# A change to a kernel

A Trainium2 kernel in raw Bass. Each change is traced through the code before it is run; then its result is given, and at the end why.

## The inputs

From the reference program:

~~~python
kernel_name = 'mk_adj_preln_d2_adj_r2_e2e5a5'
~~~

The reference program's inputs, by name, type and shape:

~~~text
x: float32 [32, 256, 128]
adj: float32 [256, 256]
L0_gnn_W1: float32 [128, 128]
L0_gnn_b1: float32 [128]
L0_gnn_W2: float32 [128, 128]
L0_gnn_b2: float32 [128]
L1_gnn_Wg0: float32 [128, 128]
L1_gnn_bg0: float32 [128]
L1_gnn_Wg1: float32 [128, 128]
L1_gnn_bg1: float32 [128]
L1_gnn_Wih: float32 [4, 512, 128]
L1_gnn_Whh: float32 [4, 512, 128]
L1_gnn_bih: float32 [4, 512]
L1_gnn_bhh: float32 [4, 512]
~~~

## The kernel

This version passes the check below. Parts that the changes do not touch are left out, as marked.

~~~python
from contextlib import ExitStack
import concourse.bass as bass
from concourse import mybir
F32 = mybir.dt.float32
BF16 = mybir.dt.bfloat16
ALU = mybir.AluOpType
ACT = mybir.ActivationFunctionType
AX = mybir.AxisListType
P = 128
TINY = 1e-30
E2_MIN = 1e-20
SEED = 1e-15
BIG = 1e15
MINOR_MIN = 1e-25
EPS = 1e-5
N_SKIP = 4
GATE = {"i": 0, "f": 1, "g": 2, "o": 3}
def gnn_kernel(nc, x, adj, W1, b1, W2, b2, Wg0, bg0, Wg1, bg1, Wih, Whh, bih, bhh, out):
    BATCH, N, D = x.shape
    NB = N // P
    K = N - 1
    WIDE_STEPS = P - 1
    CH = 16
    STEPS = N // 2
    ROWS = P // 2
    LANES = N // ROWS
    NCH = STEPS // CH
    WIDTH = (64, 128, 64)
    PTS = max(WIDTH)
    FINE = PTS // LANES
    SPAN = 4.0
    SWEEPS = len(WIDTH)
    CUTS = N // 16 - 1
    PAIRS = BATCH // 2
    GROUPS = BATCH // 4
    SLOTS = 4
    PHASE = {p: [(p, t, None) for t in range(p)] for p in range(2, N_SKIP + 1)}
    PHASE[1] = [(1, 0, 0), (1, 0, 1)]
    SETS = PAIRS // SLOTS
    UNITS = []
# ... lines 41 to 45 left out
    NU = len(UNITS)
    SUM_AT = (4, 70, 72, 138, 142)
    W3 = N // 3
    SIX = ((W3 + 1) // 2, W3 // 2)
    assert D == P and NB == 2
    with ExitStack() as ctx:
        def sb(name, shape, dt=F32):
            return ctx.enter_context(nc.sbuf_tensor(name, shape, dt))
        def sem(name):
            return ctx.enter_context(nc.semaphore(name))
        bank = [ctx.enter_context(nc.psum_tensor(f"bank{i}", [P, 512], F32)) for i in range(8)]
# ... lines 57 to 59 left out
        sel = sb("sel", [P, 2, 2, ROWS])
        fold = sb("fold", [P, 2, ROWS], BF16)
        dbh = sb("dbh", [P, STEPS]); neh = sb("neh", [P, STEPS]); e2mid = sb("e2mid", [P, 1])
        X = sb("X", [P, NB, BATCH, D])
        H = sb("H", [P, NB, BATCH, D])
        O = sb("O", [P, NB, BATCH, D])
# ... lines 66 to 69 left out
        Wl = sb("Wl", [P, 2, N_SKIP, 4, D])
        WlT = sb("WlT", [P, 2, N_SKIP, 4, D])
        adj_sb = sb("adj_sb", [P, NB, N]); adjT = sb("adjT", [P, NB, N])
# ... lines 73 to 76 left out
        A = sb("A", [P, NB, N]); V = sb("V", [P, NB, N]); tmp = sb("tmp", [P, NB, N])
# ... lines 78 to 80 left out
        NG = sb("NG", [P, N, 2]); RC = sb("RC", [P, N, 2]); sh = sb("sh", [P, N])
# ... lines 82 to 87 left out
        RT = sb("RT", [P, NB, N]); MT = sb("MT", [P, NB, N]); Rm = sb("Rm", [P, NB, N])
        o_rows = O[:].rearrange("p b a d -> p (b a d)").rearrange("p (r n) -> p r n", n=N)
        RVT, QT, Yn, IP = (o_rows[:, i:i + 2] for i in (24, 26, 28, 30))
        QTp = PmT
        dbc = sb("dbc", [P, N]); ne2 = sb("ne2", [P, N + 1])
        gl = sb("gl", [P, N]); gh = sb("gh", [P, N]); off = sb("off", [P, N]); bnd = sb("bnd", [P, 8])
        lam = sb("lam", [P, PTS]); pa = sb("pa", [P, PTS]); pm = sb("pm", [P, PTS]); pr = sb("pr", [P, PTS])
        sgn = sb("sgn", [P, CH + 1, PTS], BF16); chg = sb("chg", [P, CH, PTS], BF16)
        unit_row = ones[:, 0:PTS]
        shift_sum = sb("shift_sum", [P, PTS + 1])
        R = o_rows[:, 18:22].rearrange("p r n -> p (r n)").rearrange("p (b k j) -> p b k j", b=NB, j=2)
        poly = o_rows[:, 0:9].rearrange("p r (i w) -> p (r i) w", w=PTS)
        ind0, ind1 = (o_rows[:, i:i + 2].rearrange("p r n -> p (r n)") for i in (10, 12))
        down = o_rows[:, 14:15].rearrange("p r (i w) -> p (r i) w", w=PTS)
        mid = o_rows[:, 15:18].rearrange("p r (i w) -> p (r i) w", w=PTS)
        cnt = sb("cnt", [P, LANES]); lo = sb("lo", [P, LANES]); junk3 = sb("junk3", [P, LANES, 64]); lamj = sb("lamj", [P, 2])
        dl4, q4, r4, gam, delta, aa, bb, zl, zr = (o_rows[:, i:j] for i, j in (
            (0, 4), (4, 8), (8, 12), (12, 14), (14, 16), (16, 18), (18, 20), (20, 22), (22, 24)))
        gmin = sb("gmin", [P, 2]); z = sb("z", [P, 2, N]); ssq = sb("ssq", [P, 2]); zn = sb("zn", [P, 2]); rn = sb("rn", [P, 2])
        nn4 = o_rows[:, 12:16]
        SEGS = 4 * (N // CH)
        uv = o_rows[:, 16:25].rearrange("p r n -> p (r n)")[:, 0:SEGS * 2 * (CH + 2)].rearrange("p (c e i) -> p c e i", e=2, i=CH + 2)
# ... lines 110 to 113 left out
        lead = pm_flat[:, 2 * SEGS:4 * SEGS].rearrange("p (q c e) -> p q c e", q=4, e=2)
        segm = pm_flat[:, 4 * SEGS:5 * SEGS]
        prod = sb("prod", [P, 4, 2, 2]); lmag = sb("lmag", [P, 4, 2]); lmax = sb("lmax", [P, 4])
        rec = Wl[:].rearrange("p i k g d -> p (i k g d)")[:, 2048:2048 + 4 * (N // CH) * (CH + 1)].rearrange("p (q c i) -> p q c i", q=4, i=CH + 1)
        nbs = drow
        Zk, U, UT = Gs, A, V
        cut = {n: sb(f"cut_{n}", [P, 2, CUTS]) for n in ("e", "sg", "t", "a", "b", "g", "ok", "st", "w")}
        b16 = sb("b16", [P, 2, 16]); b32 = sb("b32", [P, 2, 8]); b64 = sb("b64", [P, 2, 4]); b128 = sb("b128", [P, 2, 2])
        pick = sb("pick", [P, 2, 8]); sig = sb("sig", [P, 2]); s1 = sb("s1", [P, 2]); s2 = sb("s2", [P, 2])
        w_rows = Wl[:].rearrange("p i k g d -> p (i k g d)").rearrange("p (r n) -> p r n", n=512)
        aggs, hid = w_rows[:, 0:2], w_rows[:, 2:4]
        b2bc = sb("b2bc", [P, D]); bg0m = sb("bg0m", [P, NB, D]); bg1m = sb("bg1m", [P, N])
        bg1row = sb("bg1row", [1, D])
        third = Wl[:].rearrange("p i k g d -> p (i k g d)")[:, 0:2 * 3 * 2 * SLOTS * W3].rearrange("p (e t a w) -> p e t a w", e=2, t=3, a=2 * SLOTS)
        HT = O[:].rearrange("p b a d -> p (b a d)").rearrange("p (a n) -> p a n", n=N)
# ... lines 129 to 131 left out
        S = {n: sem(n) for n in """x_in adj_in w_in b_in lw_in consts dve_link colsum deg_rdy root0 diag_rdy drow_rdy lap_rdy
            lt_rdy adjT_rdy adjT_cp wlt_ps wlt_cp biases
            x_ready xrow_ready sig_ready root_ready g1_ready y_part y01_ready y0_ready y1_ready half_ready pb_ready p_ready c_ready
            xm_ready ym_ready vt_ready v_ready kc_ready ncp_ready sy_ready yb_ready t_ready s_ready prow_ready cx_ready gq_ready w_ready z_ready add0 add1 upd0 upd1 s_hist d0_ready seed_rdy half_upd
            ln_sum ln_mean ln_var ln_root ln_rstd ln_shift ln_norm
            wy_act wy_pool wy_pe poly_half sgn_ready chg_ready sweep_ps sweep_used ends_in ends_ps down_cp loc_in loc_ps sgn_carry
            z_norm z_root z_signed zt_ps zt_cp u_ps u_cp
            hT_ps hT_cp hw_ps hw_cp l0_agg l0_hids l1_y_ps l1_z_ps l0_o l0_os l0_y l0_x ln2_stats ln2_root ln2_norm ln2_relu
            l1_agg l1_aggs l1_y l1_ys l1_agg2 l1_agg2s l1_z l1_zs bgm_ps
            third_rdy gate_ps gate_act cell_rdy tanh_rdy h_rdy ig_rdy tr_ps out_add out_dma""".split()}
        block = ctx.enter_context(nc.Block())
        def halves(t):
            return t.rearrange("p (b n) -> p b n", b=NB)
        def window(c, p, t, part):
            if part is not None:
                return HT[:, 2 * c + part:2 * c + part + 1, :]
            if p == 2:
                return HT[:, 2 * c:2 * c + 2, t * P:(t + 1) * P]
            if p == 3:
                q = c % SLOTS
                return third[:, c // SLOTS % 2, t, 2 * q:2 * q + 2, :]
            o = (t % 2) * P
            return HT[:, 2 * c:2 * c + 2, o + t // 2:o + P:2]
        def sixth(rows, t, s):
            r, i = (3 * s + t) % 2, (3 * s + t) // 2
            return HT[:, rows, r * P + i:r * P + i + 3 * (SIX[s] - 1) + 1:3]
        def gate_at(p, q, i):
            n = 256 if p == 1 else 2 * (N // p)
            if p == 4:
                return bank[2 * q][:, n * i:n * (i + 1)]
            return bank[2 * q + i // 2][:, 256 * (i % 2):256 * (i % 2) + n]
        @block.sync
        def _(sp):
            sp.dma_start(adj_sb[:], adj.rearrange("(b p) n -> p b n", p=P)).then_inc(S["adj_in"], 16)
            xv = x.rearrange("a (p b) d -> p b a d", b=NB)
            for b in range(NB):
# ... lines 168 to 170 left out
            for i, w in enumerate((Wih, Whh)):
                sp.dma_start(Wl[:, i], w.rearrange("k (g p) d -> p k g d", p=P)).then_inc(S["lw_in"], 16)
            with nc.allow_non_contiguous_dma(reason="bias columns"):
                for i, w in enumerate((b1, bg1)):
# ... lines 175 to 241 left out
                g.tensor_tensor(V[:, bs, k], x, vt[:, bs], ALU.subtract).then_inc(S["v_ready"], 1)
# ... lines 243 to 245 left out
            def wy(i):
                act, me = S["wy_act"], S["wy_pool"]
                if i == 0:
                    pool.wait_ge(act, 1)
                    pool.wait_ge(S["v_ready"], K)
                    for b in range(NB):
                        ins = g.tensor_tensor(Vh[:, b], V[:, b], sc[:], ALU.mult)
                    ins.then_inc(me, 1)
                elif i == 1:
                    pool.wait_ge(act, 2)
                    g.affine_select(out=Pm[:], in_=Gs[:], compare_op=ALU.is_gt, fill=0.0, base=0,
                                    pattern=[[-P, NB], [1, N]], channel_multiplier=-1).then_inc(me, 1)
                elif i == 2:
                    pool.wait_ge(act, 4)
                    g.tensor_tensor(RT[:], ident[:], PmT[:], ALU.subtract).then_inc(me, 1)
                    g.tensor_tensor(MT[:], ident[:], PmT[:], ALU.add).then_inc(me, 1)
                elif i < 17 and i % 2 == 1:
                    r = (i - 3) // 2
                    pool.wait_ge(act, 5 + 3 * r)
                    g.tensor_tensor(IP[:], ident[:], Pm[:], ALU.add).then_inc(me, 1)
                elif i == 18:
                    pool.wait_ge(act, 27)
                    g.tensor_tensor(Yn[:], Yn[:], ident[:], ALU.add).then_inc(me, 1)
                    pool.wait_ge(me, 12)
                    g.tensor_tensor(Yn[:], Yn[:], ident[:], ALU.add).then_inc(me, 1)
                elif i == 21:
                    pool.wait_ge(act, 30)
                    g.tensor_tensor(QTp[:].rearrange("p b (r i) -> p b i r", r=2), QT[:].rearrange("p b (i r) -> p b i r", r=2),
                                    ident[:].rearrange("p b (i r) -> p b i r", r=2), ALU.add).then_inc(me, 1)
# ... lines 275 to 287 left out
        def _(act):
# ... lines 289 to 332 left out
            act.wait_ge(S["c_ready"], K)
            a(sc[:], RC[:, :, 1], ACT.Sqrt, scale=-1.0).then_inc(S["wy_act"], 1)
            def evac(dst, src, scale=1.0):
                a(dst[:], halves(bank[src][:]), ACT.Copy, scale=scale).then_inc(S["wy_act"], 1)
            def wy(i):
                if 1 <= i <= 21:
                    act.wait_ge(S["wy_pe"], i)
                if i == 1:
                    evac(Gs, 1); evac(VT, 2)
                elif i == 2:
                    evac(PmT, 1)
                elif 3 <= i <= 16:
                    if i % 2 == 1:
                        act.wait_ge(S["wy_pool"], 4 + (i - 3) // 2)
                        evac(Pm, 1); evac(PmT, 2)
                    else:
                        evac(RT, 3)
                elif i == 17:
                    evac(Rm, 1)
                elif i == 18:
                    evac(Yn, 2, -1.0)
                elif i == 19:
                    evac(RT, 1)
                elif i == 20:
                    evac(RVT, 2)
                elif i == 21:
                    evac(QT, 1, -1.0)
            for s in range(SWEEPS):
                w = WIDTH[s]
                for c in range(NCH):
                    u = s * NCH + c
                    for h in range(2):
                        act.wait_ge(S["poly_half"], 2 * u + h + 1)
                        if u:
                            act.wait_ge(S["chg_ready"], 2 * u + h - 1)
                        o = 8 * h
                        a(sgn[:, o + 1:o + 9, 0:w], poly[:, o + 2:o + 10, 0:w], ACT.Sign).then_inc(S["sgn_ready"], 1)
                    act.wait_ge(S["chg_ready"], 2 * u + 1)
                    if c + 1 < NCH:
                        a(sgn[:, 0, 0:w], poly[:, CH + 1, 0:w], ACT.Sign).then_inc(S["sgn_carry"], 1)
                    else:
                        a(sgn[:, 0], unit_row, ACT.Sign).then_inc(S["sgn_carry"], 1)
                    if 1 <= u <= 21:
                        wy(u)
                    if 22 <= u < 24:
                        for q in range(4):
                            act.wait_ge(S["wlt_ps"], 4 * (u - 22) + q + 1)
                            a(WlT[:, u - 22, q], bank[4 + q % 2][:].rearrange("p (g d) -> p g d", g=4), ACT.Copy).then_inc(S["wlt_cp"], 1)
                act.wait_ge(S["ends_ps"], s + 1)
                a(down[:, :, 0:w], bank[6][:, 0:2 * w].rearrange("p (i w) -> p i w", w=w), ACT.Copy).then_inc(S["down_cp"], 1)
            for c in range(PAIRS + 1):
                if c < PAIRS:
                    act.wait_ge(S["hT_ps"], c + 1)
                    if c >= 2:
                        act.wait_ge(S["hw_ps"], c - 1)
                    a(aggs[:, c % 2], bank[2 + c % 2][:], ACT.Copy).then_inc(S["hT_cp"], 1)
                if c >= 1:
                    e = c - 1
                    act.wait_ge(S["hw_ps"], e + 1)
                    a(H[:, :, 2 * e:2 * e + 2].rearrange("p b a d -> p a b d"), bank[4 + e % 2][:].rearrange("p (a b d) -> p a b d", a=2, b=NB),
                      ACT.Copy).then_inc(S["hw_cp"], 1)
            act.wait_ge(S["z_norm"], 1)
            a(zn[:], ssq[:], ACT.Sqrt).then_inc(S["z_root"], 1)
            act.wait_ge(S["zt_ps"], 1)
            a(Zk[:], halves(bank[1][:]), ACT.Copy).then_inc(S["zt_cp"], 1)
            act.wait_ge(S["u_ps"], 1)
            a(U[:], halves(bank[2][:]), ACT.Copy).then_inc(S["u_cp"], 1)
            act.wait_ge(S["u_ps"], 2)
            a(UT[:], halves(bank[3][:]), ACT.Copy).then_inc(S["u_cp"], 1)
            for c in range(PAIRS + 5):
                if c < PAIRS:
# ... lines 404 to 446 left out
        def _(pe):
            mm = nc.tensor.matmul
            idf = ident[:, 0, 0:P]
            def mm256(dst, L, R):
                for m in range(NB):
                    for b in range(NB):
                        last = mm(bank[dst][:, m * N:(m + 1) * N], L[:, b, m * P:(m + 1) * P], R[:, b, :], start=(b == 0), stop=(b == 1))
                return last
            def tr256(dst, src):
                for b in range(NB):
                    for j in range(NB):
                        last = nc.tensor.transpose(bank[dst][:, j * N + b * P:j * N + (b + 1) * P], src[:, b, j * P:(j + 1) * P], idf)
                return last
# ... lines 460 to 507 left out
            def wy(i):
                act, pool, me = S["wy_act"], S["wy_pool"], S["wy_pe"]
                if i == 1:
                    pe.wait_ge(pool, 1)
                    mm256(1, Vh, Vh)
                    tr256(2, Vh).then_inc(me, 1)
                elif i == 2:
                    pe.wait_ge(act, 3)
                    pe.wait_ge(pool, 2)
                    tr256(1, Pm).then_inc(me, 1)
                elif i <= 16:
                    r = (i - 3) // 2
                    if i % 2 == 1:
                        pe.wait_ge(act, 4 + 3 * r)
                        mm256(1, PmT, Pm)
                        mm256(2, Pm, PmT).then_inc(me, 1)
                    else:
                        pe.wait_ge(act, 6 + 3 * r)
                        pe.wait_ge(pool, 5 + r)
                        mm256(3, IP, RT).then_inc(me, 1)
                elif i == 17:
                    pe.wait_ge(act, 25)
                    tr256(1, RT).then_inc(me, 1)
                elif i == 18:
                    pe.wait_ge(act, 26)
                    mm256(2, MT, Rm).then_inc(me, 1)
                elif i == 19:
                    pe.wait_ge(pool, 13)
                    mm256(1, Yn, RT).then_inc(me, 1)
                elif i == 20:
                    pe.wait_ge(act, 28)
                    mm256(2, RT, VT).then_inc(me, 1)
                elif i == 21:
                    pe.wait_ge(act, 29)
                    mm256(1, RVT, VT).then_inc(me, 1)
            for s in range(SWEEPS):
                w = WIDTH[s]
                for c in range(NCH):
                    u = s * NCH + c
                    if 1 <= u <= 21:
                        wy(u)
                    if 22 <= u < 24:
                        for q in range(4):
                            if u == 22 and q == 0:
                                pe.wait_ge(S["lw_in"], 32)
                            m = 4 * (u - 22) + q
                            if m >= 2:
                                pe.wait_ge(S["wlt_cp"], m - 1)
                            for gt in range(4):
                                last = nc.tensor.transpose(bank[4 + q % 2][:, gt * P:(gt + 1) * P], Wl[:, u - 22, q, gt], idf)
                            last.then_inc(S["wlt_ps"], 1)
                    if c == 0 and s:
                        pe.wait_ge(S["sweep_used"], s)
                    for h in range(2):
                        pe.wait_ge(S["chg_ready"], 2 * u + h + 1)
                        n = 512 // w
                        for o in range(8 * h, 8 * h + 8, n):
                            last = mm(bank[0][:], fold[:].rearrange("p a r -> p (a r)"), chg[:, o:o + n, 0:w], start=(c == 0 and o == 0), stop=(c == NCH - 1 and o == 16 - n))
                        last.then_inc(S["sweep_ps"], 1)
                pe.wait_ge(S["ends_in"], s + 1)
                for o in range(2):
                    last = mm(bank[6 + o][:, 0:2 * w], sel[:, o].rearrange("p a r -> p (a r)"), poly[:, 0:2, 0:w], start=True, stop=True)
                last.then_inc(S["ends_ps"], 1)
                if s == 0:
                    pe.wait_ge(S["loc_in"], 1)
                    for j in range(LANES):
                        mm(bank[7][:, j * P:j * P + w + 1], ind0[0:ROWS, j * P:(j + 1) * P], shift_sum[0:ROWS, 0:w + 1], start=True, stop=True)
                        last = mm(bank[7][:, j * P + w + 1:j * P + w + 2], ind1[0:ROWS, j * P:(j + 1) * P], ones[0:ROWS, 0:1], start=True, stop=True)
                    last.then_inc(S["loc_ps"], 1)
            pe.wait_ge(S["ln_norm"], NB * BATCH)
            pe.wait_ge(S["wy_act"], 30)
            pe.wait_ge(S["wlt_cp"], 8)
            pe.wait_ge(S["w_in"], 64)
            for c in range(PAIRS + 1):
# ... lines 582 to 597 left out
            pe.wait_ge(S["b_in"], 16 * 7)
            pe.wait_ge(S["down_cp"], SWEEPS)
            mm(bank[6][:, 0:D], ones[0:1, :], bias_row[:, 0, :], start=True, stop=True)
            for b in range(NB):
# ... lines 602 to 616 left out
            def aggregate(dst, c, M):
                for a_ in range(2):
                    for b in range(NB):
                        last = mm(bank[dst][:, a_ * N:(a_ + 1) * N], H[:, b, 2 * c + a_, :], M[:, b, :], start=(b == 0), stop=(b == 1))
                return last
# ... lines 622 to 673 left out
            def give_back(c, dst):
                for a_ in range(2):
                    for b in range(NB):
                        last = nc.tensor.transpose(bank[dst][:, (b * 2 + a_) * P:(b * 2 + a_ + 1) * P], HT[:, 2 * c + a_, b * P:(b + 1) * P], idf)
                last.then_inc(S["tr_ps"], 1)
# ... lines 679 to 708 left out
        def _(dve):
            v = nc.vector
            n_link = [0]
            def link(ins):
                n_link[0] += 1
                ins.then_inc(S["dve_link"], 1)
                dve.wait_ge(S["dve_link"], n_link[0])
            def mark(ins):
                n_link[0] += 1
                return ins.then_inc(S["dve_link"], 1)
# ... lines 719 to 848 left out
            def changes(n, w):
                dve.wait_ge(S["sgn_ready"], n + 1)
                if n % 2 == 0 and n:
                    dve.wait_ge(S["sgn_carry"], n // 2)
                if n >= 2:
                    dve.wait_ge(S["sweep_ps"], n - 1)
                o = 8 * (n % 2)
                tt(chg[:, o:o + 8, 0:w], sgn[:, o + 1:o + 9, 0:w], sgn[:, o:o + 8, 0:w], ALU.mult).then_inc(S["chg_ready"], 1)
            for s in range(SWEEPS):
                w = WIDTH[s]
                if s == 0:
                    link(ts(lam[:, 0:w], grid[:], step, bnd[:, 3:4], ALU.mult, ALU.add))
                else:
                    f = w // LANES
                    link(ts(step, step, 1.0 / f, None, ALU.mult))
                    for j in range(LANES):
                        ins = ts(lam[:, j * f:(j + 1) * f], fine[:, 0:f], step, lo[:, j:j + 1], ALU.mult, ALU.add)
                    link(ins)
                    dve.wait_ge(S["sgn_ready"], 2 * s * NCH)
                v.memset(poly[:, 0], 0.0)
                link(v.memset(poly[:, 1], 1.0))
                for c in range(NCH):
                    u = s * NCH + c
                    for i in range(CH):
                        k = CH * c + i
                        if u and i % 8 == 0:
                            dve.wait_ge(S["sgn_ready"], 2 * u - 1 + i // 8)
                        if u and i == 8:
                            dve.wait_ge(S["sgn_carry"], u)
                        if i % 8 == 4 and (c or i > 8):
                            changes(2 * u + i // 8 - 1, w)
                        link(stt(out=pa[:, 0:w], in0=lam[:, 0:w], scalar=dbh[:, k:k + 1], in1=poly[:, i + 1, 0:w], op0=ALU.subtract, op1=ALU.mult))
                        ins = stt(out=poly[:, i + 2, 0:w], in0=poly[:, i, 0:w], scalar=neh[:, k:k + 1], in1=pa[:, 0:w], op0=ALU.mult, op1=ALU.add)
                        if i % 8 < 7:
                            link(ins)
                        else:
                            ins.then_inc(S["poly_half"], 1)
                            dve.wait_ge(S["poly_half"], 2 * u + i // 8 + 1)
                    if c % 2 == 0:
                        link(v.tensor_copy(poly[:, 0:2, 0:w], poly[:, CH:CH + 2, 0:w]))
                        continue
                    x0, x1 = poly[:, CH, 0:w], poly[:, CH + 1, 0:w]
                    stt(out=pm[:, 0:w], in0=x0, scalar=-1.0, in1=x0, op0=ALU.mult, op1=ALU.max)
                    link(stt(out=pr[:, 0:w], in0=x1, scalar=-1.0, in1=x1, op0=ALU.mult, op1=ALU.max))
                    link(stt(out=pm[:, 0:w], in0=pm[:, 0:w], scalar=TINY, in1=pr[:, 0:w], op0=ALU.max, op1=ALU.max))
                    link(v.reciprocal(pr[:, 0:w], pm[:, 0:w]))
                    tt(poly[:, 0, 0:w], x0, pr[:, 0:w], ALU.mult)
                    ins = tt(poly[:, 1, 0:w], x1, pr[:, 0:w], ALU.mult)
                    if c + 1 < NCH:
                        link(ins)
                ins.then_inc(S["ends_in"], 1)
                changes(2 * (s + 1) * NCH - 1, w)
                dve.wait_ge(S["down_cp"], s + 1)
                x0, x1, y0, y1 = down[:, 0, 0:w], down[:, 1, 0:w], bank[7][:, 0:w], bank[7][:, w:2 * w]
                m0, m1, m2, m3, m4 = (mid[:, i, 0:w] for i in range(5))
                tt(m0, x0, y0, ALU.mult)
# ... lines 905 to 911 left out
                link(tt(m3, m1, m2, ALU.subtract))
                dve.wait_ge(S["sweep_ps"], 2 * (s + 1) * NCH)
                v.tensor_reduce(shift_sum[:, 0:w], bank[0][:].rearrange("p (g i) -> p i g", i=w), AX.X, ALU.add).then_inc(S["sweep_used"], 1)
                dve.wait_ge(S["sweep_used"], s + 1)
                link(tt(shift_sum[:, 0:w], shift_sum[:, 0:w], m3, ALU.add))
                if s == 0:
# ... lines 918 to 920 left out
                    link(ts(ind0, tau, shift_sum[:, 0:1], None, ALU.is_gt))
                    tt(ind0, ind0, ind1, ALU.subtract).then_inc(S["loc_in"], 1)
                    dve.wait_ge(S["loc_ps"], 1)
                    for j in range(LANES):
                        link(ts(junk3[:, j], bank[7][:, j * P:j * P + w], tau_col[:, j:j + 1], None, ALU.is_lt, ALU.add, accum_out=cnt[:, j:j + 1]))
# ... lines 926 to 953 left out
            def wide(m, i):
                return m[:, :, i:i + 1].to_broadcast([P, SEGS, 2])
            tt(term1[:, 0], wide(nseg, 0), uv[:, :, :, 0], ALU.mult)
            for i in range(CH):
                mark(tt(term0, wide(dseg, i), uv[:, :, :, i + 1], ALU.mult))
                if i + 1 < CH:
                    tt(term1[:, (i + 1) % 2], wide(nseg, i + 1), uv[:, :, :, i + 1], ALU.mult)
                dve.wait_ge(S["dve_link"], n_link[0])
                link(tt(uv[:, :, :, i + 2], term0, term1[:, i % 2], ALU.add))
            for e in range(2):
# ... lines 964 to 986 left out
            link(ins)
            link(tt(uv[:, :, 0, 1:CH + 2], uv[:, :, 0, 1:CH + 2], uv[:, :, 1, 1:CH + 2], ALU.add))
            pp = uv[:, :, 0].rearrange("p (q c) i -> p q c i", q=4)
            dve.wait_ge(S["wlt_ps"], 8)
            now = pp[:, :, :, 1:CH + 2]
            link(ts(rec, now, 0.0, MINOR_MIN, ALU.is_equal, ALU.mult))
            link(tt(now, now, rec, ALU.add))
# ... lines 994 to 1071 left out
            def norm2(gr):
                dve.wait_ge(S["ln2_root"], gr + 1)
                link(v.reciprocal(stats2[:, :, 4 * gr:4 * gr + 4, 0], rstd2[:, :, 4 * gr:4 * gr + 4]))
                for i in range(4 * gr, 4 * gr + 4):
                    for b in range(NB):
                        ins = ts(H[:, b, i], X[:, b, i], mv2[:, b, i, 0:1], stats2[:, b, i, 0:1], ALU.subtract, ALU.mult)
                    if i % 2:
                        ins.then_inc(S["ln2_norm"], 1)
# ... lines 1080 to 1130 left out
            def residual(c, src):
                dve.wait_ge(S["tr_ps"], c + 1)
                xs = X[:, :, 2 * c:2 * c + 2, :]
                tt(xs, xs, bank[src][:].rearrange("p (b a d) -> p b a d", a=2, b=NB), ALU.add).then_inc(S["out_add"], 1)
# ... lines 1135 to 1155 left out
_INS = ['x', 'adj', 'L0_gnn_W1', 'L0_gnn_b1', 'L0_gnn_W2', 'L0_gnn_b2', 'L1_gnn_Wg0', 'L1_gnn_bg0', 'L1_gnn_Wg1', 'L1_gnn_bg1',
        'L1_gnn_Wih', 'L1_gnn_Whh', 'L1_gnn_bih', 'L1_gnn_bhh']
def kernel(**inputs):
# ... lines 1159 to 1163 left out
    for name in _INS:
        a = np.ascontiguousarray(inputs[name])
        arrays[f"in_{name}"] = a
        args.append(nc.dram_tensor(f"in_{name}", a.shape, mybir.dt.from_np(a.dtype), kind="ExternalInput").ap())
    args.append(nc.dram_tensor("out_0", inputs["x"].shape, F32, kind="ExternalOutput").ap())
# ... lines 1169 to 1172 left out
~~~

## The check

Each version is built for the chip and then run in the instruction-level simulator with its race detector on. The run must end, and the outputs must be finite and agree with the reference within bounds. A version can fail by a data race, a semaphore race, a deadlock, NaN or inf, wrong values, a read of memory that it has not written, or a refusal by the build. The simulator fills memory that was never written with NaN and refuses most reads of bytes that still belong to an earlier tile.

## Change 1, to the kernel above

~~~diff
--- before.py
+++ after.py
@@ -24,7 +24,8 @@
     STEPS = N // 2
     ROWS = P // 2
     LANES = N // ROWS
-    NCH = STEPS // CH
+    BLK = STEPS // 2
+    NCH = BLK // CH
     WIDTH = (64, 128, 64)
     PTS = max(WIDTH)
     FINE = PTS // LANES
@@ -91,19 +92,24 @@
         QTp = PmT
         dbc = sb("dbc", [P, N]); ne2 = sb("ne2", [P, N + 1])
         gl = sb("gl", [P, N]); gh = sb("gh", [P, N]); off = sb("off", [P, N]); bnd = sb("bnd", [P, 8])
-        lam = sb("lam", [P, PTS]); pa = sb("pa", [P, PTS]); pm = sb("pm", [P, PTS]); pr = sb("pr", [P, PTS])
-        sgn = sb("sgn", [P, CH + 1, PTS], BF16); chg = sb("chg", [P, CH, PTS], BF16)
-        unit_row = ones[:, 0:PTS]
+        lam = sb("lam", [P, PTS]); pa = sb("pa", [P, PTS])
+        scales = adj_sb[:].rearrange("p r (i w) -> p (r i) w", w=PTS); pm, pr = scales[:, 0:2], scales[:, 2:4]
+        pb2 = RC[:].rearrange("p n j -> p (n j)")[:, 0:2 * PTS].rearrange("p (i w) -> p i w", w=PTS)
+        corr = sb("corr", [P, PTS], BF16)
+        sgn = sb("sgn", [P, 2, CH + 1, PTS], BF16); chg = sb("chg", [P, 2, CH, PTS], BF16)
         shift_sum = sb("shift_sum", [P, PTS + 1])
         R = o_rows[:, 18:22].rearrange("p r n -> p (r n)").rearrange("p (b k j) -> p b k j", b=NB, j=2)
-        poly = o_rows[:, 0:9].rearrange("p r (i w) -> p (r i) w", w=PTS)
-        ind0, ind1 = (o_rows[:, i:i + 2].rearrange("p r n -> p (r n)") for i in (10, 12))
-        down = o_rows[:, 14:15].rearrange("p r (i w) -> p (r i) w", w=PTS)
-        mid = o_rows[:, 15:18].rearrange("p r (i w) -> p (r i) w", w=PTS)
-        cnt = sb("cnt", [P, LANES]); lo = sb("lo", [P, LANES]); junk3 = sb("junk3", [P, LANES, 64]); lamj = sb("lamj", [P, 2])
+        poly = o_rows[:, 0:23].rearrange("p r (i w) -> p (r i) w", w=PTS)
+        ind0, ind1 = (m[:].rearrange("p r n -> p (r n)") for m in (below, A))
+        unit_row = ones[:, 0:PTS]
+        rings = poly[:, 0:32].rearrange("p (q i) w -> p q i w", q=2)
+        late = o_rows[:, 18:24].rearrange("p r (i w) -> p (r i) w", w=PTS)
+        mid, down, ends, ab = late[:, 0:5], late[:, 5:7], late[:, 7:9], late[:, 9:11]
+        uvs = tmp[:].rearrange("p r (i w) -> p (r i) w", w=PTS)
+        cnt = sb("cnt", [P, LANES]); lo = sb("lo", [P, LANES]); junk3 = RC[:].rearrange("p n j -> p (n j)")[:, 2 * PTS:2 * PTS + 64 * LANES].rearrange("p (q w) -> p q w", w=64); lamj = sb("lamj", [P, 2])
         dl4, q4, r4, gam, delta, aa, bb, zl, zr = (o_rows[:, i:j] for i, j in (
             (0, 4), (4, 8), (8, 12), (12, 14), (14, 16), (16, 18), (18, 20), (20, 22), (22, 24)))
-        gmin = sb("gmin", [P, 2]); z = sb("z", [P, 2, N]); ssq = sb("ssq", [P, 2]); zn = sb("zn", [P, 2]); rn = sb("rn", [P, 2])
+        gmin = sb("gmin", [P, 2]); z = adj_sb; ssq = sb("ssq", [P, 2]); zn = sb("zn", [P, 2]); rn = sb("rn", [P, 2])
         nn4 = o_rows[:, 12:16]
         SEGS = 4 * (N // CH)
         uv = o_rows[:, 16:25].rearrange("p r n -> p (r n)")[:, 0:SEGS * 2 * (CH + 2)].rearrange("p (c e i) -> p c e i", e=2, i=CH + 2)
@@ -114,7 +120,7 @@
         lead = pm_flat[:, 2 * SEGS:4 * SEGS].rearrange("p (q c e) -> p q c e", q=4, e=2)
         segm = pm_flat[:, 4 * SEGS:5 * SEGS]
         prod = sb("prod", [P, 4, 2, 2]); lmag = sb("lmag", [P, 4, 2]); lmax = sb("lmax", [P, 4])
-        rec = Wl[:].rearrange("p i k g d -> p (i k g d)")[:, 2048:2048 + 4 * (N // CH) * (CH + 1)].rearrange("p (q c i) -> p q c i", q=4, i=CH + 1)
+        rec = o_rows[:, 26:31].rearrange("p r n -> p (r n)")[:, 0:4 * (N // CH) * (CH + 1)].rearrange("p (q c i) -> p q c i", q=4, i=CH + 1)
         nbs = drow
         Zk, U, UT = Gs, A, V
         cut = {n: sb(f"cut_{n}", [P, 2, CUTS]) for n in ("e", "sg", "t", "a", "b", "g", "ok", "st", "w")}
@@ -122,7 +128,7 @@
         pick = sb("pick", [P, 2, 8]); sig = sb("sig", [P, 2]); s1 = sb("s1", [P, 2]); s2 = sb("s2", [P, 2])
         w_rows = Wl[:].rearrange("p i k g d -> p (i k g d)").rearrange("p (r n) -> p r n", n=512)
         aggs, hid = w_rows[:, 0:2], w_rows[:, 2:4]
-        b2bc = sb("b2bc", [P, D]); bg0m = sb("bg0m", [P, NB, D]); bg1m = sb("bg1m", [P, N])
+        b2bc, bg1m = xjunk, sh; bg0m = sb("bg0m", [P, NB, D])
         bg1row = sb("bg1row", [1, D])
         third = Wl[:].rearrange("p i k g d -> p (i k g d)")[:, 0:2 * 3 * 2 * SLOTS * W3].rearrange("p (e t a w) -> p e t a w", e=2, t=3, a=2 * SLOTS)
         HT = O[:].rearrange("p b a d -> p (b a d)").rearrange("p (a n) -> p a n", n=N)
@@ -134,12 +140,18 @@
             x_ready xrow_ready sig_ready root_ready g1_ready y_part y01_ready y0_ready y1_ready half_ready pb_ready p_ready c_ready
             xm_ready ym_ready vt_ready v_ready kc_ready ncp_ready sy_ready yb_ready t_ready s_ready prow_ready cx_ready gq_ready w_ready z_ready add0 add1 upd0 upd1 s_hist d0_ready seed_rdy half_upd
             ln_sum ln_mean ln_var ln_root ln_rstd ln_shift ln_norm
-            wy_act wy_pool wy_pe poly_half sgn_ready chg_ready sweep_ps sweep_used ends_in ends_ps down_cp loc_in loc_ps sgn_carry
+            wy_act wy_pool wy_pe poly_half sgn_ready chg_ready sweep_ps sweep_used ends_in corr_ready ends_ps down_cp loc_in loc_ps sgn_carry
             z_norm z_root z_signed zt_ps zt_cp u_ps u_cp
             hT_ps hT_cp hw_ps hw_cp l0_agg l0_hids l1_y_ps l1_z_ps l0_o l0_os l0_y l0_x ln2_stats ln2_root ln2_norm ln2_relu
             l1_agg l1_aggs l1_y l1_ys l1_agg2 l1_agg2s l1_z l1_zs bgm_ps
             third_rdy gate_ps gate_act cell_rdy tanh_rdy h_rdy ig_rdy tr_ps out_add out_dma""".split()}
         block = ctx.enter_context(nc.Block())
+        def ring_a(j):
+            return (j - 1) % 16
+        def ring_u(j):
+            return 16 + (j - 1) % 16
+        def ring_v(j):
+            return 32 + (j + 1) % 4
         def halves(t):
             return t.rearrange("p (b n) -> p b n", b=NB)
         def window(c, p, t, part):
@@ -359,25 +371,25 @@
                     evac(QT, 1, -1.0)
             for s in range(SWEEPS):
                 w = WIDTH[s]
-                for c in range(NCH):
-                    u = s * NCH + c
-                    for h in range(2):
-                        act.wait_ge(S["poly_half"], 2 * u + h + 1)
-                        if u:
-                            act.wait_ge(S["chg_ready"], 2 * u + h - 1)
-                        o = 8 * h
-                        a(sgn[:, o + 1:o + 9, 0:w], poly[:, o + 2:o + 10, 0:w], ACT.Sign).then_inc(S["sgn_ready"], 1)
-                    act.wait_ge(S["chg_ready"], 2 * u + 1)
-                    if c + 1 < NCH:
-                        a(sgn[:, 0, 0:w], poly[:, CH + 1, 0:w], ACT.Sign).then_inc(S["sgn_carry"], 1)
-                    else:
-                        a(sgn[:, 0], unit_row, ACT.Sign).then_inc(S["sgn_carry"], 1)
-                    if 1 <= u <= 21:
-                        wy(u)
-                    if 22 <= u < 24:
-                        for q in range(4):
-                            act.wait_ge(S["wlt_ps"], 4 * (u - 22) + q + 1)
-                            a(WlT[:, u - 22, q], bank[4 + q % 2][:].rearrange("p (g d) -> p g d", g=4), ACT.Copy).then_inc(S["wlt_cp"], 1)
+                for n in range(2 * s * NCH, 2 * (s + 1) * NCH):
+                    o = 8 * (n % 2)
+                    act.wait_ge(S["poly_half"], n + 1)
+                    if n >= 2:
+                        act.wait_ge(S["chg_ready"], n - 1)
+                    a(sgn[:, :, o + 1:o + 9, 0:w], rings[:, :, o:o + 8, 0:w], ACT.Sign).then_inc(S["sgn_ready"], 1)
+                    if n % 2:
+                        act.wait_ge(S["chg_ready"], n)
+                        act.wait_ge(S["sgn_ready"], n + 1)
+                        if n + 1 < 2 * (s + 1) * NCH:
+                            a(sgn[:, :, 0, 0:w], sgn[:, :, CH, 0:w], ACT.Copy).then_inc(S["sgn_carry"], 1)
+                        else:
+                            a(sgn[:, :, 0], unit_row.unsqueeze(1).to_broadcast([P, 2, PTS]), ACT.Copy).then_inc(S["sgn_carry"], 1)
+                    if 1 <= n <= 21:
+                        wy(n)
+                    if n % 2 == 0 and 2 <= n <= 16:
+                        m = n // 2 - 1
+                        act.wait_ge(S["wlt_ps"], m + 1)
+                        a(WlT[:, m // 4, m % 4], bank[4 + m % 2][:].rearrange("p (g d) -> p g d", g=4), ACT.Copy).then_inc(S["wlt_cp"], 1)
                 act.wait_ge(S["ends_ps"], s + 1)
                 a(down[:, :, 0:w], bank[6][:, 0:2 * w].rearrange("p (i w) -> p i w", w=w), ACT.Copy).then_inc(S["down_cp"], 1)
             for c in range(PAIRS + 1):
@@ -542,32 +554,35 @@
                     mm256(1, RVT, VT).then_inc(me, 1)
             for s in range(SWEEPS):
                 w = WIDTH[s]
-                for c in range(NCH):
-                    u = s * NCH + c
-                    if 1 <= u <= 21:
-                        wy(u)
-                    if 22 <= u < 24:
-                        for q in range(4):
-                            if u == 22 and q == 0:
-                                pe.wait_ge(S["lw_in"], 32)
-                            m = 4 * (u - 22) + q
-                            if m >= 2:
-                                pe.wait_ge(S["wlt_cp"], m - 1)
-                            for gt in range(4):
-                                last = nc.tensor.transpose(bank[4 + q % 2][:, gt * P:(gt + 1) * P], Wl[:, u - 22, q, gt], idf)
-                            last.then_inc(S["wlt_ps"], 1)
-                    if c == 0 and s:
+                n0, n1 = 2 * s * NCH, 2 * (s + 1) * NCH
+                for n in range(n0, n1):
+                    if 1 <= n <= 21:
+                        wy(n)
+                    if n % 2 == 0 and 2 <= n <= 16:
+                        m = n // 2 - 1
+                        if m == 0:
+                            pe.wait_ge(S["lw_in"], 32)
+                        if m >= 2:
+                            pe.wait_ge(S["wlt_cp"], m - 1)
+                        for gt in range(4):
+                            last = nc.tensor.transpose(bank[4 + m % 2][:, gt * P:(gt + 1) * P], Wl[:, m // 4, m % 4, gt], idf)
+                        last.then_inc(S["wlt_ps"], 1)
+                    if n == n0 and s:
                         pe.wait_ge(S["sweep_used"], s)
-                    for h in range(2):
-                        pe.wait_ge(S["chg_ready"], 2 * u + h + 1)
-                        n = 512 // w
-                        for o in range(8 * h, 8 * h + 8, n):
-                            last = mm(bank[0][:], fold[:].rearrange("p a r -> p (a r)"), chg[:, o:o + n, 0:w], start=(c == 0 and o == 0), stop=(c == NCH - 1 and o == 16 - n))
-                        last.then_inc(S["sweep_ps"], 1)
-                pe.wait_ge(S["ends_in"], s + 1)
-                for o in range(2):
-                    last = mm(bank[6 + o][:, 0:2 * w], sel[:, o].rearrange("p a r -> p (a r)"), poly[:, 0:2, 0:w], start=True, stop=True)
-                last.then_inc(S["ends_ps"], 1)
+                    if n + 1 == n1:
+                        pe.wait_ge(S["ends_in"], s + 1)
+                        for o in range(2):
+                            last = mm(bank[6 + o][:, 0:2 * w], sel[:, o].rearrange("p a r -> p (a r)"), ends[:, :, 0:w], start=True, stop=True)
+                        last.then_inc(S["ends_ps"], 1)
+                        pe.wait_ge(S["corr_ready"], s + 1)
+                        mm(bank[0][:, 0:w], fold[:].rearrange("p a r -> p (a r)"), corr[:, 0:w], start=False, stop=False)
+                    pe.wait_ge(S["chg_ready"], n + 1)
+                    g = 512 // w
+                    for q in range(2):
+                        for o in range(8 * (n % 2), 8 * (n % 2) + 8, g):
+                            last = mm(bank[0][:], fold[:].rearrange("p a r -> p (a r)"), chg[:, q, o:o + g, 0:w], start=(n == n0 and q == 0 and o == 0),
+                                      stop=(n + 1 == n1 and q == 1 and o == 16 - g))
+                    last.then_inc(S["sweep_ps"], 1)
                 if s == 0:
                     pe.wait_ge(S["loc_in"], 1)
                     for j in range(LANES):
@@ -853,7 +868,13 @@
                 if n >= 2:
                     dve.wait_ge(S["sweep_ps"], n - 1)
                 o = 8 * (n % 2)
-                tt(chg[:, o:o + 8, 0:w], sgn[:, o + 1:o + 9, 0:w], sgn[:, o:o + 8, 0:w], ALU.mult).then_inc(S["chg_ready"], 1)
+                tt(chg[:, :, o:o + 8, 0:w], sgn[:, :, o + 1:o + 9, 0:w], sgn[:, :, o:o + 8, 0:w], ALU.mult).then_inc(S["chg_ready"], 1)
+            def pair(j, w):
+                return poly[:, ring_u(j):ring_v(j) + 1:ring_v(j) - ring_u(j), 0:w]
+            def begin(w):
+                for row, rows, val in ((14, 1, 0.0), (15, 1, 1.0), (30, 1, 0.0), (31, 2, 1.0), (33, 1, 0.0)):
+                    ins = v.memset(poly[:, row:row + rows, 0:w], val)
+                return mark(ins)
             for s in range(SWEEPS):
                 w = WIDTH[s]
                 if s == 0:
@@ -864,40 +885,78 @@
                     for j in range(LANES):
                         ins = ts(lam[:, j * f:(j + 1) * f], fine[:, 0:f], step, lo[:, j:j + 1], ALU.mult, ALU.add)
                     link(ins)
-                    dve.wait_ge(S["sgn_ready"], 2 * s * NCH)
-                v.memset(poly[:, 0], 0.0)
-                link(v.memset(poly[:, 1], 1.0))
-                for c in range(NCH):
-                    u = s * NCH + c
-                    for i in range(CH):
-                        k = CH * c + i
-                        if u and i % 8 == 0:
-                            dve.wait_ge(S["sgn_ready"], 2 * u - 1 + i // 8)
-                        if u and i == 8:
-                            dve.wait_ge(S["sgn_carry"], u)
-                        if i % 8 == 4 and (c or i > 8):
-                            changes(2 * u + i // 8 - 1, w)
-                        link(stt(out=pa[:, 0:w], in0=lam[:, 0:w], scalar=dbh[:, k:k + 1], in1=poly[:, i + 1, 0:w], op0=ALU.subtract, op1=ALU.mult))
-                        ins = stt(out=poly[:, i + 2, 0:w], in0=poly[:, i, 0:w], scalar=neh[:, k:k + 1], in1=pa[:, 0:w], op0=ALU.mult, op1=ALU.add)
-                        if i % 8 < 7:
-                            link(ins)
+                if s == 0:
+                    dve.wait_ge(S["v_ready"], K)
+                    dve.wait_ge(S["wy_act"], 1)
+                    begin(w)
+                lam2 = lam[:, 0:w].unsqueeze(1).to_broadcast([P, 2, w])
+                dve.wait_ge(S["dve_link"], n_link[0])
+                done_a = done_b = ("dve_link", n_link[0])
+                for j in range(BLK):
+                    n = 2 * s * NCH + j // 8
+                    if n >= 2 and j % 8 == 0:
+                        dve.wait_ge(S["sgn_ready"], n - 1)
+                    if j % 8 == 4 and j > 8:
+                        changes(n - 1, w)
+                    if j == 36:
+                        dve.wait_ge(S["dve_link"], scale)
+                        mark(tt(poly[:, 2:4, 0:w], poly[:, 2:4, 0:w], pr[:, 0:1, 0:w].to_broadcast([P, 2, w]), ALU.mult))
+                        done_a = ("dve_link", n_link[0])
+                        uv_now = poly[:, 18:46].rearrange("p (e i) w -> p e i w", e=2)[:, :, 0:2, 0:w]
+                        mark(tt(uv_now, uv_now, pr[:, 1:2, 0:w].unsqueeze(1).to_broadcast([P, 2, 2, w]), ALU.mult))
+                        done_b = ("dve_link", n_link[0])
+                    dve.wait_ge(S[done_a[0]], done_a[1])
+                    mark(stt(out=pa[:, 0:w], in0=lam[:, 0:w], scalar=dbh[:, j:j + 1], in1=poly[:, ring_a(j), 0:w], op0=ALU.subtract, op1=ALU.mult))
+                    prod_a = n_link[0]
+                    dve.wait_ge(S[done_b[0]], done_b[1])
+                    mark(stt(out=pb2[:, :, 0:w], in0=lam2, scalar=dbh[:, BLK + j:BLK + j + 1], in1=pair(j, w), op0=ALU.subtract, op1=ALU.mult))
+                    prod_b = n_link[0]
+                    dve.wait_ge(S["dve_link"], prod_a)
+                    mark(stt(out=poly[:, ring_a(j + 1), 0:w], in0=poly[:, ring_a(j - 1), 0:w], scalar=neh[:, j:j + 1], in1=pa[:, 0:w], op0=ALU.mult, op1=ALU.add))
+                    done_a = ("dve_link", n_link[0])
+                    dve.wait_ge(S["dve_link"], prod_b)
+                    ins = stt(out=pair(j + 1, w), in0=pair(j - 1, w), scalar=neh[:, BLK + j:BLK + j + 1], in1=pb2[:, :, 0:w], op0=ALU.mult, op1=ALU.add)
+                    if j % 8 == 7:
+                        ins.then_inc(S["poly_half"], 1)
+                        done_b = ("poly_half", n + 1)
+                    else:
+                        mark(ins)
+                        done_b = ("dve_link", n_link[0])
+                    if j in (31, 59):
+                        dve.wait_ge(S[done_b[0]], done_b[1])
+                        ra = ring_a(j)
+                        uv_now = poly[:, 30:34] if j == 31 else poly[:, 26:38].rearrange("p (e i) w -> p e i w", e=2)[:, :, 0:2]
+                        v.tensor_reduce(pm[:, 0, 0:w], poly[:, ra:ra + 2, 0:w].rearrange("p i w -> p w i"), AX.X, ALU.max, apply_absolute_value=True)
+                        if j == 31:
+                            mark(v.tensor_reduce(pm[:, 1, 0:w], uv_now[:, :, 0:w].rearrange("p i w -> p w i"), AX.X, ALU.max, apply_absolute_value=True))
                         else:
-                            ins.then_inc(S["poly_half"], 1)
-                            dve.wait_ge(S["poly_half"], 2 * u + i // 8 + 1)
-                    if c % 2 == 0:
-                        link(v.tensor_copy(poly[:, 0:2, 0:w], poly[:, CH:CH + 2, 0:w]))
-                        continue
-                    x0, x1 = poly[:, CH, 0:w], poly[:, CH + 1, 0:w]
-                    stt(out=pm[:, 0:w], in0=x0, scalar=-1.0, in1=x0, op0=ALU.mult, op1=ALU.max)
-                    link(stt(out=pr[:, 0:w], in0=x1, scalar=-1.0, in1=x1, op0=ALU.mult, op1=ALU.max))
-                    link(stt(out=pm[:, 0:w], in0=pm[:, 0:w], scalar=TINY, in1=pr[:, 0:w], op0=ALU.max, op1=ALU.max))
-                    link(v.reciprocal(pr[:, 0:w], pm[:, 0:w]))
-                    tt(poly[:, 0, 0:w], x0, pr[:, 0:w], ALU.mult)
-                    ins = tt(poly[:, 1, 0:w], x1, pr[:, 0:w], ALU.mult)
-                    if c + 1 < NCH:
-                        link(ins)
-                ins.then_inc(S["ends_in"], 1)
+                            mark(v.tensor_reduce(pm[:, 1, 0:w], uv_now[:, :, :, 0:w].rearrange("p e i w -> p w e i"), AX.XY, ALU.max, apply_absolute_value=True))
+                        scale = n_link[0]
+                    elif j in (32, 60):
+                        dve.wait_ge(S["dve_link"], scale)
+                        mark(ts(pm[:, :, 0:w], pm[:, :, 0:w], TINY, None, ALU.max))
+                        scale = n_link[0]
+                    elif j in (33, 61):
+                        dve.wait_ge(S["dve_link"], scale)
+                        mark(v.reciprocal(pr[:, :, 0:w], pm[:, :, 0:w]))
+                        scale = n_link[0]
+                x_ab, x_uv = ab[:, :, 0:w], uvs[:, :, 0:w]
+                dve.wait_ge(S[done_b[0]], done_b[1])
+                tt(x_ab, poly[:, 14:16, 0:w], pr[:, 0:1, 0:w].to_broadcast([P, 2, w]), ALU.mult)
+                link(tt(x_uv, poly[:, 30:34, 0:w], pr[:, 1:2, 0:w].to_broadcast([P, 4, w]), ALU.mult))
+                tt(x_uv[:, 0:2], x_uv[:, 0:2], x_ab[:, 1:2].to_broadcast([P, 2, w]), ALU.mult)
+                link(tt(x_uv[:, 2:4], x_uv[:, 2:4], x_ab[:, 0:1].to_broadcast([P, 2, w]), ALU.mult))
+                tt(ends[:, :, 0:w], x_uv[:, 0:2], x_uv[:, 2:4], ALU.add).then_inc(S["ends_in"], 1)
+                tt(mid[:, 0, 0:w], x_ab[:, 0], x_ab[:, 1], ALU.mult)
+                link(tt(mid[:, 1, 0:w], x_ab[:, 0], poly[:, 31, 0:w], ALU.mult))
+                dve.wait_ge(S["ends_in"], s + 1)
+                link(tt(mid[:, 1, 0:w], mid[:, 1, 0:w], ends[:, 1, 0:w], ALU.mult))
+                ts(mid[:, 0, 0:w], mid[:, 0, 0:w], 0.0, 2.0, ALU.is_gt, ALU.mult)
+                link(ts(mid[:, 1, 0:w], mid[:, 1, 0:w], 0.0, 2.0, ALU.is_gt, ALU.mult))
+                tt(corr[:, 0:w], mid[:, 1, 0:w], mid[:, 0, 0:w], ALU.subtract).then_inc(S["corr_ready"], 1)
                 changes(2 * (s + 1) * NCH - 1, w)
+                if s + 1 < SWEEPS:
+                    begin(WIDTH[s + 1])
                 dve.wait_ge(S["down_cp"], s + 1)
                 x0, x1, y0, y1 = down[:, 0, 0:w], down[:, 1, 0:w], bank[7][:, 0:w], bank[7][:, w:2 * w]
                 m0, m1, m2, m3, m4 = (mid[:, i, 0:w] for i in range(5))
@@ -987,7 +1046,7 @@
             link(ins)
             link(tt(uv[:, :, 0, 1:CH + 2], uv[:, :, 0, 1:CH + 2], uv[:, :, 1, 1:CH + 2], ALU.add))
             pp = uv[:, :, 0].rearrange("p (q c) i -> p q c i", q=4)
-            dve.wait_ge(S["wlt_ps"], 8)
+            dve.wait_ge(S["wy_pool"], 14)
             now = pp[:, :, :, 1:CH + 2]
             link(ts(rec, now, 0.0, MINOR_MIN, ALU.is_equal, ALU.mult))
             link(tt(now, now, rec, ALU.add))
~~~

### Trace

1. The hunks, in order.
   - Constants: BLK=64, NCH=4, so n runs over 8 half-blocks per sweep and 24 in all.
   - Buffers: pm/pr in adj_sb; pb2 and junk3 in RC; new corr; sgn/chg gain an axis of 2; poly is 46 slots of O; ind0/ind1 on below/A; late slots; uvs on tmp; z on adj_sb.
   - rec moves to O rows 26 to 30; b2bc and bg1m are aliased to xjunk and sh.
   - Semaphore corr_ready; functions ring_a, ring_u, ring_v.
   - ACT: Sign over two rings, carry Copy, WlT copies at even n from 2 to 16.
   - PE: the same schedule in banks 4/5, ends in banks 6/7, a corr matmul in bank 0.
   - DVE: `changes`, `pair`, `begin`, the two-block recurrence, delayed scaling, the ends and corr arithmetic.
   - The rec wait becomes wy_pool 14.

2. O map. poly slots in use are 0-15 (a), 16-31 (u) and 32-35 (v). late starts at row 18, which is slot 36: mid 36-40, down 41-42, ends 43-44, ab 45-46. No live ring slot overlaps them. RVT, QT, Yn and IP occupy rows 24-31, above late. These close.

3. rec holds 4*16*17=1088 floats, inside rows 26-30, and overlaps QT, Yn and IP. The wy_pool increments are 1 (i=0), 1 (i=1), 2 (i=2), 7 (odd i 3..15), 2 (i=18) and 1 (i=21), a total of 14. The last one is Pool's read of QT, so `dve.wait_ge(S["wy_pool"], 14)` orders rec after it. Yn and IP fed PE matmuls earlier in that chain. Closed.

4. RC: ACT reads RC[:, :, 1] for `sc` and raises wy_act to 1. DVE waits v_ready K and wy_act 1 before its first pb2 write. Pool's V work is covered by v_ready. pb2 takes floats 0-255 and junk3 256-511, so they are disjoint.

5. Hidden lines: the first writer of sgn row 0 for both rings, and the other users of below, A, tmp, adj_sb, xjunk and sh, are left out. No finding is taken from them.

6. Could the sign handshake lock? DVE calls changes(0) at j=12, changes(3) at j=36, changes(6) at j=60 and changes(7) at the end. In sweep 1, j=12 gives n=9, so changes(8), which needs sgn_carry 4. ACT raises that at n=7 after chg_ready 7, which needs only changes(6). ACT at n=8 overwrites rows 1-8 after chg_ready 7, the last reader of those rows. PE at n=7 waits ends_in, then corr_ready, then chg_ready 8, the order in which DVE raises them. For m=2 at n=6, PE waits wlt_cp 1, raised by ACT at n=2. No cycle appears.

7. Are the ring slots right? `begin` sets a(-1)=0, a(0)=1 in 14/15, u(-1)=0, u(0)=1 in 30/31, and v(-1)=1, v(0)=0 in 32/33. pair(0) is 31:34:2, giving slots 31 and 33; pair(1) is 16:35:18, giving 16 and 34. At the end a63,a64 are in 14,15, u63,u64 in 30,31 and v63,v64 in 32,33. ends = a64*u + a63*v is the full continuant.

8. Is the sign correction right? The ratio P/(a63*u) is a64/a63 + v/u. v/u falls where u keeps its sign and rises where it changes. The sum of sign products therefore differs by 2*[final>0] - 2*[initial>0], which is mid 1 minus mid 0. corr holds only -2, 0 or 2, exact in BF16. Its matmul follows matmuls that covered all of bank 0 and uses start=False, so it accumulates. The values agree.

9. Scaling slots. At j=31, slots 14,15 and 30-33 are the current pairs. At j=36 the current pairs are a35,a36 in 2,3, u35,u36 in 18,19, and v35,v36 in 32,33; both views address those. At j=59 they are 10,11, 26,27 and 32,33. All match.

10. Is the j=36 multiply ordered after step 35? The last lines of j=35 are:
   - `mark(stt(out=poly[:, ring_a(j + 1), 0:w] ...))`, writing slot 3, with done_a set to its count;
   - wait prod_b, a lower count;
   - `ins = stt(out=pair(j + 1, w) ...)`, writing slots 19 and 33, then `mark(ins)` with done_b.
   
   At j=36, changes(3) waits sgn_ready 4 and sweep_ps 2. The first comes from ACT after poly_half 4, raised at j=31; neither concerns step 35. Next is `dve.wait_ge(S["dve_link"], scale)`, where scale is the count of the reciprocal at j=33. Steps 34 and 35 added marks after it, so this wait is already met and says nothing about slots 3, 19 and 33.

11. The next instruction, `mark(tt(poly[:, 2:4, 0:w], poly[:, 2:4, 0:w], pr...))`, reads and rewrites slot 3. The tt on uv_now then reads slots 19 and 33. The waits on done_a and done_b stand below this block, and by then both names hold the counts of the multiplies. No wait on step 35's two final writes comes before their reads.

12. Does issue on one engine close it? The Trainium skill's VectorE page says the DRAIN does not make a same-engine read-after-write safe and that it needs a semaphore. It also reports that one intervening op removed the stale read on silicon; the pair stt and the chg multiply do intervene, but that is a measurement and orders nothing through a semaphore. The kernel's other dependent DVE pairs wait explicitly: j=31 and the sweep end both wait on done_b. The gap stays open.

13. Remaining places. The tensor_reduce at j=31/59 follows the done_b wait. The clamp and reciprocal wait on scale, their true producer. The end multiply's pr is older than later waited counts. `begin` for the next sweep follows changes(7), which waited sgn_ready 8, so ACT has read slots 14, 15, 30 and 31. corr is rewritten only after sweep_ps reached the previous sweep's total.

14. Weighing: arithmetic, slots and cross-engine handshakes hold in the printed lines. The unordered read-after-write at j=36 is on the path of every sweep and is met in the first. Hidden initialisation of sgn for the second ring is a lesser doubt. The forecast is a data race on poly slots 3, 19 and 33.

Verdict before the run: it fails with a data race (chance of passing: 14 in 100).

### Result

The version failed with a data race.

~~~text
RaceCondition: Single-core race (core 0)
READ(O) without proper synchronization with prior op WRITE(O) which is DVE instruction #4402, but this READ is only synchronized with DVE instructions through #4401.
Prior Instruction I-22575 : DVE TensorScalarPtr wait:S[dve_link]>=177 out=[dt.float32@O_set+384:[[8192, 128], [1, 64]]] in=[dt.float32@O_set+128:[[8192, 128], [1, 64]], dt.float32@neh_set+35:[[128, 128], [1, 1]], dt.float32@pa_set:[[128, 128], [1, 64]]] op0=AluOpType.mult reverse0=False op1=AluOpType.add reverse1=False apply_transpose=False is_tensor_scalar_addr=False is_scalar_tensor_tensor=True is_tensor_tensor_scan=False negate_second_output=False  update:S[dve_link]++1
Current Instruction I-22582 : DVE TensorTensor wait:S[dve_link]>=172 out=[dt.float32@O_set+256:[[8192, 128], [128, 2], [1, 64]]] in=[dt.float32@O_set+256:[[8192, 128], [128, 2], [1, 64]], dt.float32@adj_sb_set+256:[[512, 128], [0, 2], [1, 64]]] op=AluOpType.mult  update:S[dve_link]++1
~~~

## Trying a fix

Steps 10 and 11 of the trace found this. `O_set+384` is slot 3, and `neh_set+35` marks the prior write as `ring_a(36)` of j=35. The prior's 177 is its own `prod_a`; the current multiply's 172 is `scale`. By the marks, that write makes 179 and the pair write 180. Waiting on `done_b` covers both.

~~~diff
--- before.py
+++ after.py
@@ -900,5 +900,5 @@
                         changes(n - 1, w)
                     if j == 36:
-                        dve.wait_ge(S["dve_link"], scale)
+                        dve.wait_ge(S[done_b[0]], done_b[1])
                         mark(tt(poly[:, 2:4, 0:w], poly[:, 2:4, 0:w], pr[:, 0:1, 0:w].to_broadcast([P, 2, w]), ALU.mult))
                         done_a = ("dve_link", n_link[0])
~~~

At j=36, `done_b` holds the count of step 35's pair write, the latest mark. It therefore covers slots 3, 19 and 33 and also the reciprocal that `scale` named. The wait needs only earlier DVE work, so it adds no deadlock and no count changes. What remains is what the first race may hide: initialisation of the second `sgn` ring and the earlier users of the aliased buffers, all in left-out lines. These keep the forecast below certainty. Chance of passing: 77 in 100.

The patched version failed with a data race.

~~~text
RaceCondition: Single-core race (core 0)
WRITE(O) without proper synchronization with prior op READ(O) which is DVE instruction #4536, but this WRITE is only synchronized with DVE instructions through #4535.
Prior Instruction I-22846 : DVE TensorTensor wait:S[dve_link]>=298 out=[dt.bfloat16@corr_set:[[128, 128], [1, 64]]] in=[dt.float32@O_set+4736:[[8192, 128], [1, 64]], dt.float32@O_set+4608:[[8192, 128], [1, 64]]] op=AluOpType.subtract  update:S[corr_ready]++1
Current Instruction I-22856 : DVE TensorTensor wait:S[down_cp]>=1 out=[dt.float32@O_set+4608:[[8192, 128], [1, 64]]] in=[dt.float32@O_set+5248:[[8192, 128], [1, 64]], dt.float32@bank7_set:[[512, 128], [1, 64]]] op=AluOpType.mult 
~~~

### A second try, on top of the first

The first fault is gone; another that it hid now shows. The prior READ is the `corr` subtract: offsets 4736 and 4608 are slots 37 and 36, that is `mid` rows 1 and 0. It raises `corr_ready`, not `dve_link`. The current WRITE is `tt(m0, y0 product)`, whose destination `mid[:, 0]` is slot 36 again and which waits only for `down_cp` 1. ACT raises that after `ends_ps`, which PE raises after `ends_in`, all before `corr` need be done. `changes` and `begin` stand between without waiting for it. Change 1 set this off by using `mid` for the correction just before its old use. A repair can wait for `corr_ready` at `s + 1` before `m0`; that covers row 1 for `m1` too. The `ends` and `x_uv` reads already have `ends_in`.

~~~diff
--- before.py
+++ after.py
@@ -959,4 +959,5 @@
                     begin(WIDTH[s + 1])
                 dve.wait_ge(S["down_cp"], s + 1)
+                dve.wait_ge(S["corr_ready"], s + 1)
                 x0, x1, y0, y1 = down[:, 0, 0:w], down[:, 1, 0:w], bank[7][:, 0:w], bank[7][:, w:2 * w]
                 m0, m1, m2, m3, m4 = (mid[:, i, 0:w] for i in range(5))
~~~

The subtract raises `corr_ready` once per sweep, so `s + 1` is its exact count and both `mid` rows are free before `m0`. The producer is earlier on DVE and PE only reads the semaphore, so no deadlock or count shift follows. The prior sweep's `ab`, `uvs`, `pm` and `pr` reads are covered by later links. Sweeps 1 and 2, and the later left-out users of `A` and `adj_sb`, have not been reached yet and may hold another race. Chance of passing: 72 in 100.

The patched version passed the check.

The run confirms both waits together in the simulator; the patched version was not run on a chip. The patch cures both faults and keeps the change's two-block scheme. The `corr_ready` wait had no run without the first. Waiting on `done_b` asks slightly more than the multiply of slots 2 and 3 needs: count 179 would do there, so its overlap with the pair write is given up. The first try was wrong that what the first race may hide lies all in left-out lines: both sides of the second race, the `corr` subtract and the write of `m0`, are printed. The printed lines show no further place to mend.

## Why change 1 failed

A read of what another DVE instruction wrote needs a wait that covers that write, or an explicit drain; the first message shows a read with neither, and the Trainium skill's VectorE page agrees that queue order and the per-op DRAIN do not make such a read safe. Before the change, each step of the recurrence ended in `link(ins)` or a `poly_half` wait, and the scaling came after that wait.

The second message gives the converse: a write over bytes that an earlier DVE instruction reads needs a wait that covers the read, or an explicit drain. Before the change no correction was computed in `mid`, so no `corr` read stood in front of `m0`; the previous sweep's uses of `m0` and `m1` lay behind `link` calls.

Harm on a chip is unclear (not run). For the first fault, the page measured that one intervening DVE op removed the stale read, which is no guarantee.

The trace in hindsight. The forecast was right. Steps 10 and 11 decided it. Slots 19 and 33 are the same fault by the code; no message named them, and the patched version orders them too.

The trace missed the second race. Step 12's "The kernel's other dependent DVE pairs wait explicitly" fails if it is taken to include a write after a read: `m0` did not wait for the `corr` read, and step 13 looks at the rewriting of `corr` but not of `mid`.

Step 6 is false in "after chg_ready 7, the last reader of those rows". `changes(7)` reads sgn rows 8 to 16, so row 8's last reader raises chg_ready 8. It is covered at n=8 because DVE waits `sweep_ps` 8 before the poly_half 9 step.

Step 5 rested on left-out lines. The patched version's pass settles its doubt, and the arithmetic of steps 7 to 9, for the simulator only.

To carry over. When a scaling step is delayed into a pipelined DVE recurrence, compare the count it waits on with the counts of the latest writes to every slot it reads, not only with the count of its scale factor. When a scratch row gains a new use, check also that its next write waits for that use's last read.
